# A change to a kernel

A Trainium2 kernel in raw Bass. Each change is traced through the code before it is run; then its result is given, and at the end why.

## The inputs

From the reference program:

~~~python
kernel_name = 'mk_sandwich_d1_jaxref_r8_712bd5'
~~~

The reference program's inputs, by name, type and shape:

~~~text
L0_attn_feature: float32 [4, 1024, 128]
L0_attn_wq_w: float32 [128, 128]
L0_attn_wq_b: float32 [128]
L0_attn_w2_w: float32 [128]
L0_attn_w2_b: float32 [1]
L0_attn_ln_g: float32 [128]
L0_attn_ln_b: float32 [128]
L0_ffn_Wq: float32 [128, 128]
L0_ffn_bq: float32 [128]
L0_ffn_Wk: float32 [128, 128]
L0_ffn_bk: float32 [128]
L0_ffn_Wv: float32 [128, 128]
L0_ffn_bv: float32 [128]
L0_ffn_Wo: float32 [128, 128]
L0_ffn_bo: float32 [128]
L0_ffn_Wg: float32 [128, 8]
L0_ffn_bg: float32 [8]
L0_ffn_W1: float32 [8, 128, 512]
L0_ffn_b1: float32 [8, 512]
L0_ffn_W2: float32 [8, 512, 128]
L0_ffn_b2: float32 [8, 128]
L0_ffn_g1: float32 [128]
L0_ffn_be1: float32 [128]
L0_ffn_g2: float32 [128]
L0_ffn_be2: float32 [128]
~~~

## The kernel

This version passes the check below. Parts that the changes do not touch are left out, as marked.

~~~python
from contextlib import ExitStack
import numpy as np
import concourse.bass as bass
from concourse import mybir
F32 = mybir.dt.float32
BF16 = mybir.dt.bfloat16
U32 = mybir.dt.uint32
I32 = mybir.dt.int32
ALU = mybir.AluOpType
ACT = mybir.ActivationFunctionType
AX = mybir.AxisListType
P = 128
B, T, D = 4, 1024, 128
WIN = 64
L = 32
NK = T // L
NC = NK - WIN // L
ROW = WIN + 1
H, HD = 16, 8
HP = H // 2
E, FF = 8, 512
# ... lines 22 to 34 left out
NORMED = NC - 3
MAGIC = 0x5f3759df
CAP = 1e30
FORE = 6
FROM = L - FORE
SHORT = L - 2
def window_attention(nc, io, xt, w, stacks, s_weights, moe_dram, x1_dram, h_dram):
    ctx = ExitStack()
    with ctx:
        def sb(name, shape, dt=F32):
            return ctx.enter_context(nc.sbuf_tensor(name, shape, dt))
        def ps(name, shape, dt=F32):
            return ctx.enter_context(nc.psum_tensor(name, shape, dt))
        def sem(name):
# ... lines 49 to 55 stand in the diff
        b0 = sb("b0", [P, 1])
        b0_row = sb("b0_row", [P, FORE + L])
        zero_row = sb("zero_row", [P, FORE + L])
        stats = sb("stats", [P, NK, 6])
        mv = sb("mv", [P, NK, 2])
        std = sb("std", [P, NK])
# ... lines 62 to 71 stand in the diff
        tab0 = sb("tab0", [P, 2, FORE + WIN + L])
        tab = sb("tab", [P, 2, 2, WIN + L])
        row = sb("row", [P, 2, 2, ROW])
        nmax = sb("nmax", [P, 2])
        ex = sb("ex", [P, 4, ROW])
        z = sb("z", [P, 4])
# ... lines 78 to 81 left out
        y = sb("y", [P, 2, D])
        y_junk = sb("y_junk", [P, 6, D])
        y_sum, y_sq, y_mean, y_guess, y_half, y_rstd, y_shift = (
            sb(n, [P, 3]) for n in ("y_sum", "y_sq", "y_mean", "y_guess", "y_half", "y_rstd", "y_shift"))
        y_var = sb("y_var", [P, 3])
        pf = ps("pf", [P, 2, 4 * P])
        pq = ps("pq", [P, 2, 4 * P])
        p_s = ps("p_s", [P, 512])
        p_g = ps("p_g", [P, 512])
        p_v = ps("p_v", [P, 512])
# ... lines 92 to 105 stand in the diff
                                                   sem("s_new"), sem("s_coef"))
# ... lines 107 to 115 stand in the diff
        block = ctx.enter_context(nc.Block())
        def taking(c):
            return [(n, c - n) for n in range(3) if 0 <= c - n < NORMED]
        def sums(c):
            return sum(len(taking(i)) for i in range(c + 1))
        def rounds(c):
# ... lines 122 to 125 left out
        def _(sp):
            for b in range(B):
# ... lines 128 to 132 left out
            sp.dma_start(b0[:, :], io["w2_b"].rearrange("(d a) -> d a", a=1).broadcast_to((P, 1))).then_inc(s_w, 16)
            sp.dma_start(g_row[:, :], io["ln_g"].rearrange("(a d) -> a d", a=1).broadcast_to((P, D))).then_inc(m_w, 16)
            sp.dma_start(b_row[:, :], io["ln_b"].rearrange("(a d) -> a d", a=1).broadcast_to((P, D))).then_inc(m_w, 16)
# ... lines 136 to 138 left out
            sp.dma_start(xs_dram.rearrange("j p d -> p j d"), blank[:, :].unsqueeze(1).broadcast_to((P, NT, D)))\
                .then_inc(s_weights, 16)
            for par in range(2):
                r = 64 * par + M_ROW
                sp.dma_start(stacks["ks"][r:r + 2, :, :],
                             stacks["ones"][:, :].unsqueeze(1).broadcast_to((2, HP, T))).then_inc(s_weights, 16)
            sp.wait_ge(s_weights, loaded + 32 + 16)
            for k in range(NORMED):
                sp.wait_ge(m_x1, k + 1)
                for b in range(B):
                    q = slice(L * b, L * b + L)
                    sp.dma_start(x1_dram[b].rearrange("(k j) d -> j k d", j=L)[:, k, :], x[q, k, :]).then_inc(m_out, 16)
                sp.wait_ge(m_h, k + 1)
                for b in range(B):
                    q = slice(L * b, L * b + L)
                    sp.dma_start(h_dram[b].rearrange("(k j) d -> j k d", j=L)[:, k, :], f[q, k, :]).then_inc(m_out, 16)
            sp.wait_ge(m_out, 16 * 2 * B * NORMED)
        @block.gpsimd
        def _(pool):
            nc.gpsimd.memset(eps[:, :], EPS).then_inc(s_const, 1)
            nc.gpsimd.memset(zero_row[:, :], 0.0).then_inc(s_const, 1)
            nc.gpsimd.memset(ident[:, :], 0.0).then_inc(s_ident, 1)
# ... lines 161 to 181 stand in the diff
            def link(ins):
                links[0] += 1
                ins.then_inc(m_pool, 1)
                pool.wait_ge(m_pool, links[0])
            def applied(c):
                for n, k in taking(c - 1):
                    if n == 0:
                        pool.wait_ge(m_norm, normed(c) - (1 if (1, k - 1) in taking(c - 1) else 0))
                        link(nc.gpsimd.tensor_tensor(y[:, k % 2, :], y[:, k % 2, :], g_row[:, :], ALU.mult))
# ... lines 191 to 194 left out
            def factors(c):
                n = len(taking(c))
                pool.wait_ge(m_sum, sums(c))
                nc.gpsimd.tensor_scalar(y_mean[:, :], y_sum[:, :], -1.0 / D, None, ALU.mult).then_inc(m_mean, 1)
                pool.wait_ge(m_sq, sums(c))
                link(nc.gpsimd.tensor_scalar(y_var[:, :], y_sq[:, :], 1.0 / D, EPS, ALU.mult, ALU.add))
                link(nc.gpsimd.tensor_scalar(y_guess[:, :].bitcast(I32), y_var[:, :].bitcast(I32), -0.5, float(MAGIC), ALU.mult,
                                             ALU.add))
                link(nc.gpsimd.tensor_scalar(y_var[:, :], y_var[:, :], -0.5, None, ALU.mult))
                for i in range(3):
                    link(nc.gpsimd.tensor_tensor(y_half[:, :], y_guess[:, :], y_guess[:, :], ALU.mult))
                    link(nc.gpsimd.tensor_tensor(y_half[:, :], y_half[:, :], y_var[:, :], ALU.mult))
                    link(nc.gpsimd.tensor_scalar(y_half[:, :], y_half[:, :], 1.5, None, ALU.add))
                    link(nc.gpsimd.tensor_tensor((y_rstd if i == 2 else y_guess)[:, :], y_guess[:, :], y_half[:, :], ALU.mult))
                nc.gpsimd.tensor_tensor(y_shift[:, :], y_mean[:, :], y_rstd[:, :], ALU.mult).then_inc(m_shift, 1)
            def gated(c):
                pool.wait_ge(m_tanh, c + 1)
                link(nc.gpsimd.tensor_tensor(y[:, c % 2, :], y[:, c % 2, :], f[:, c, :], ALU.mult))
                nc.gpsimd.tensor_tensor(y[:, c % 2, :], y[:, c % 2, :], f[:, c, :], ALU.add).then_inc(m_y, 1)
            nc.gpsimd.memset(y_sum[:, :], 0.0).then_inc(m_zero, 1)
            nc.gpsimd.memset(y_sq[:, :], 1.0).then_inc(m_zero, 1)
# ... lines 216 to 244 stand in the diff
            act.wait_ge(s_const, 2)
            nc.scalar.activation(std[:, :], mv[:, :, 1], ACT.Sqrt, bias=eps[:, :]).then_inc(s_std, 1)
            for g in range(8):
                act.wait_ge(s_ft, g + 1)
                if g >= 2:
                    act.wait_ge(s_pq, g - 1)
                if g == 2:
                    act.wait_ge(s_vt0, 2)
                nc.scalar.copy(ft[:, g % 2, :], pf[:, g % 2, :]).then_inc(s_ftc, 1)
# ... lines 254 to 258 left out
            def gate(c):
                if c > 1:
                    act.wait_ge(m_x1, c - 1)
                    act.sem_inc(s_pace_act, 1)
                act.wait_ge(s_vall, c + 1)
                nc.scalar.activation(y[:, c % 2, :], v_all[:, c + 1, :], ACT.Tanh).then_inc(m_tanh, 1)
# ... lines 265 to 268 left out
                act.wait_ge(m_mean, rounds(c))
                nc.scalar.activation(y_junk[:, 3 + n, :], source(n, k), ACT.Square, bias=y_mean[:, n:n + 1],
                                     accum_out=y_sq[:, n:n + 1]).then_inc(m_sq, 1)
            def norm(n, k, c):
                act.wait_ge(m_shift, rounds(c - 1))
                nc.scalar.activation(f[:, k, :] if n == 2 else source(n, k), source(n, k), ACT.Identity,
# ... lines 275 to 289 stand in the diff
                    if c or r:
                        act.sem_inc(s_pace_act, 1)
# ... lines 292 to 313 stand in the diff
                dve.wait_ge(s_x[b], 16)
            for k in range(NK):
                nc.vector.bn_stats(stats[:, k, :], x[:, k, :]).then_inc(s_stats, 1)
            for k in range(NK):
                dve.wait_ge(s_stats, k + 1)
                nc.vector.bn_aggr(mv[:, k, :], stats[:, k, :]).then_inc(s_mv, 1)
# ... lines 320 to 322 left out
            for k in range(NK):
                nc.vector.tensor_scalar(f[:, k, :], x[:, k, :], mv[:, k, 0:1], rstd[:, k:k + 1], ALU.subtract,
                                        ALU.mult).then_inc(s_f, 1)
            dve.wait_ge(s_w, 64)
            for g in range(8):
                dve.wait_ge(s_pq, g + 1)
# ... lines 329 to 336 stand in the diff
            nc.vector.memset(bdg[:, :, :], 0.0).then_inc(s_init, 1)
            dve.wait_ge(s_ident, 2)
            dve.wait_ge(s_const, 2)
            nc.vector.tensor_scalar(b0_row[:, :], zero_row[:, :], b0[:, :], None, ALU.add).then_inc(s_init, 1)
            dve.wait_ge(s_init, 6)
            for b in range(B):
                q = slice(L * b, L * b + L)
                for u in range(2):
# ... lines 345 to 351 stand in the diff
            def divided(to, g0, g1, n, done):
                nc.vector.scalar_tensor_tensor(to, rz[:, n % 4:n % 4 + 1].unsqueeze(1).broadcast_to((P, g1 - g0, 1)),
                                               1.0 / CAP, raw[:, g0:g1].unsqueeze(2), ALU.max, ALU.mult)\
                    .then_inc(done, 1)
            def coefficients(n):
                c, r = n // L, n % L
                dve.wait_ge(s_raw, 2 * n + 2)
                divided(tab[:, c % 2, :, r + WIN:r + ROW], 1, 3, n, s_coef)
            def shuffled(m, c, q, start):
                src = tab0[:, c % 2, start:start + ROW]
# ... lines 362 to 367 left out
            def next_table(c):
                dve.wait_ge(s_scores, c + 2)
                nc.vector.tensor_scalar(tab0[:, (c + 1) % 2, 0:WIN], p_s[:, 0:WIN], b0[:, :], None, ALU.add)\
                    .then_inc(s_table, 1)
            def next_products(c, i):
                if i == 0:
                    dve.wait_ge(s_fill, c + 1)
                    dve.sem_inc(s_pace, 1)
                    dve.wait_ge(s_table, c + 3)
                else:
                    dve.wait_ge(s_next, FORE * c + i)
                products(4, FROM + i, tab0[:, (c + 1) % 2, i:i + ROW], s_raw_next)
            def next_score(c, i):
                dve.wait_ge(s_raw_next, FORE * c + i + 1)
                divided(tab0[:, (c + 1) % 2, WIN + i:ROW + i].unsqueeze(2), 4, 5, FROM + i, s_next)
            nc.vector.tensor_copy(tab0[:, 0, WIN:], b0_row[:, :]).then_inc(s_table, 1)
            dve.wait_ge(s_table, 1)
            dve.sem_inc(s_pace, 1)
            dve.wait_ge(s_scores, 1)
            nc.vector.tensor_scalar(tab0[:, 0, FORE:FORE + WIN], p_s[:, 0:WIN], b0[:, :], None, ALU.add)\
                .then_inc(s_table, 1)
            dve.wait_ge(s_table, 2)
            dve.sem_inc(s_pace, 1)
            nc.vector.stream_shuffle(row[:, 0, 1, :], tab0[:, 0, FORE:FORE + ROW], [0] * L).then_inc(s_row, 1)
            shuffled(1, 0, 1, FORE)
            dve.wait_ge(s_row, 1)
            nc.vector.reduce_max(nmax[:, 0:1], row[:, 0, 1, :], AX.X, negate=True).then_inc(s_max, 1)
            dve.wait_ge(s_bdc, 1)
            for c in range(NC):
                more = c < NC - 1
                for r in range(L):
                    n = L * c + r
                    final = n == NC * L - 1
# ... lines 401 to 414 left out
                    if r < SHORT:
                        products(0, n, tab0[:, c % 2, FORE + r:FORE + r + ROW], s_raw_score)
# ... lines 417 to 420 left out
                    if not final:
                        dve.wait_ge(s_raw_new, n + 1)
                        dve.sem_inc(s_pace, 1)
                        dve.wait_ge(s_rz, n + 1)
                        divided(row[:, (n + 1) % 2, 1, WIN - 1:WIN].unsqueeze(2), 3, 4, n, s_new)
                    if more and r == L - 3:
                        next_score(c, 1)
                    if more and r == L - 1:
                        next_score(c, 5)
                    if r < SHORT:
                        dve.wait_ge(s_raw_score, m)
                        divided(tab0[:, c % 2, FORE + r + WIN:FORE + r + ROW].unsqueeze(2), 0, 1, n, s_score)
                    if more and r == L - 4:
# ... lines 434 to 440 stand in the diff
                        dve.wait_ge(s_coef, n)
                    products(1, n, tab[:, c % 2, 0, r:r + ROW], s_raw)
                    if more and r == L - 2:
                        next_score(c, 4)
                    products(2, n, tab[:, c % 2, 1, r:r + ROW], s_raw)
                    if more and r == L - 3:
                        next_score(c, 2)
                    if r < SHORT:
                        dve.wait_ge(s_score, m)
                        dve.sem_inc(s_pace, 1)
                        shuffled(n + 2, c, r + 2, FORE + r + 1)
                    elif more:
                        dve.wait_ge(s_next, FORE * c + FORE - L + 1 + r)
                        dve.sem_inc(s_pace, 1)
                        shuffled(n + 2, c + 1, r + 2 - L, FORE + r + 1 - L)
                    if more and r == FROM + 1:
                        next_table(c)
                    if more and r == L - 4:
                        next_score(c, 0)
                    if more and r == L - 3:
# ... lines 461 to 467 stand in the diff
            pe.wait_ge(s_ident, 2)
            for g in range(8):
                pe.wait_ge(s_f, 4 * g + 4)
                if g >= 2:
                    pe.wait_ge(s_ftc, g - 1)
                for k in range(4):
                    ins = nc.tensor.transpose(pf[:, g % 2, P * k:P * k + P], f[:, 4 * g + k, :], ident[:, :])
                ins.then_inc(s_ft, 1)
                pe.wait_ge(s_ftc, g + 1)
# ... lines 477 to 515 stand in the diff
            ins.then_inc(s_pv, 1)
def middle(nc, io, xt, x1_dram, h_dram):
    ctx = ExitStack()
    with ctx:
        def sb(name, shape, dt=F32):
            return ctx.enter_context(nc.sbuf_tensor(name, shape, dt))
        def sem(name):
            return ctx.enter_context(nc.semaphore(name))
        x, f, eps = xt["x"], xt["f"], xt["eps"]
        y = xt["v_all"][:, 1:, :]
# ... lines 526 to 528 left out
        starts = (NORMED, NORMED + 3, NK)
        G, REST = len(starts) - 1, NK - NORMED
# ... lines 531 to 534 left out
        def ks(g):
            return slice(starts[g], starts[g + 1])
        def chunks(g):
            return range(starts[g], starts[g + 1])
        def done(n, g):
            return REST * n + starts[g + 1] - NORMED
        def wide(t, g):
            return t[:, :].unsqueeze(1).broadcast_to((P, len(chunks(g)), D))
# ... lines 543 to 549 left out
        def _(sp):
            def out(to, batches, src, g):
                for b in range(batches):
                    q = slice(L * (b % B), L * (b % B) + L)
                    sp.dma_start(to[b].rearrange("(k j) d -> j k d", j=L)[:, ks(g), :], src[q, ks(g), :])\
                        .then_inc(m_out, 16)
            def first(g):
                sp.wait_ge(m_res, g + 1)
                out(x1_dram, B, x, g)
            def second(g):
                sp.wait_ge(m_norm, done(2, g))
                out(h_dram, B, f, g)
            pipelined(first, second)
            sp.wait_ge(m_out, 16 * 2 * B * G)
# ... lines 564 to 579 left out
        def _(pool):
            for g in range(G):
                pool.wait_ge(m_norm, done(0, g))
                nc.gpsimd.tensor_tensor(y[:, ks(g), :], y[:, ks(g), :], wide(g_row, g), ALU.mult).then_inc(m_scaled, 1)
        @block.vector
        def _(dve):
            for n in range(3):
                def statistics(g):
                    if n == 0:
                        dve.wait_ge(m_tanh, g + 1)
                        nc.vector.scalar_tensor_tensor(y[:, ks(g), :], y[:, ks(g), :], 1.0, f[:, ks(g), :], ALU.add,
                                                       ALU.mult).then_inc(m_y, 1)
# ... lines 592 to 605 left out
                    for k in chunks(g):
                        dve.wait_ge(m_stats, REST * n + k - NORMED + 1)
                        nc.vector.bn_aggr(mv[:, k, :], stats[:, k, :]).then_inc(m_var, 1)
                def factors(g):
# ... lines 610 to 612 left out
                    nc.vector.scalar_tensor_tensor(shift[:, ks(g)], mv[:, ks(g), 0], -1.0, rstd[:, ks(g)], ALU.mult,
                                                   ALU.mult).then_inc(m_shift, 1)
                pipelined(statistics, factors)
def constants(ctx, nc):
    def sb(name, shape, dt=F32):
        return ctx.enter_context(nc.sbuf_tensor(name, shape, dt))
    w = {n: sb(f"w_{n}", [P, D]) for n in ("Wq", "Wk", "Wv", "Wo")}
    w["Wg"] = sb("w_Wg", [P, E])
    w["W1"] = sb("w_W1", [P, E, FF])
    w["W2"] = sb("w_W2", [P, E, FC, D])
    w["b2"] = sb("w_b2", [E, D])
    w["b1"] = sb("w_b1", [E * FC, P])
    w["bqk"] = sb("w_bqk", [1, 4, D])
    for n in ("bv", "bo", "g1", "be1", "g2", "be2"):
        w[n] = sb(f"w_{n}", [P, D])
# ... lines 628 to 630 left out
def load_constants(sp, w, io, arrived):
# ... lines 632 to 640 left out
    for k, n in enumerate(("bq", "bk")):
        pairs += [(to[:, 2 * k, :], row(n))]
        pairs += [(of[:, 2 * k + 1, :, t, :], halves(n)[:, :, 1 - t, :]) for t in range(2)]
    pairs += [(w[n][:, :], row(n).broadcast_to((P, D))) for n in ("bv", "bo", "g1", "be1", "g2", "be2")]
    pairs += [(w["bg"][:, :], row("bg").broadcast_to((P, E))), (w["cos"][:, :], io["cos"]), (w["sin"][:, :], io["sin"])]
# ... lines 646 to 683 left out
def order(s):
    attn, moe, last = s < B, s > 0, s == B - 1
# ... lines 686 to 743 left out
    halves = in_turn(READY if moe else FIRST_READY, HP if last else HP + READY)
# ... lines 745 to 776 left out
    for u in range(HP * QT):
# ... lines 778 to 783 left out
        yield "B", hp, kt, 0
# ... lines 785 to 803 left out
        yield "B", hp, kt, 1
# ... lines 805 to 822 left out
        if not last:
# ... lines 824 to 850 left out
        self.pair, self.prior = pair, prior
# ... lines 852 to 857 left out
PER_BATCH = {"A": 2 * QT * HP, "B": 2 * QT * HP, "HS": NG}
def pair_index(x, s):
    if x[0] in ("A", "B"):
        return 2 * QT * HP * max(s, 0) + 2 * QT * x[1] + 2 * x[2] + x[3]
    return NG * (s - 1) + x[1] if x[0] == "HS" else FC * x[1] + x[2]
def passes(engine, steps_of):
    pairs = []
    def one(steps, s, ring, n):
        for x in steps:
# ... lines 867 to 872 left out
            if x[0] in ("A", "B", "HS", "HH"):
# ... lines 874 to 878 left out
    for s in range(B):
        n = one(order(s), s, "main", n)
    one(order(B), B, "late", 0)
NORMS = [(1, 0)] + [x for s in range(2, B + 1) for x in ((s, 0), (s - 1, 1), (s - 1, 2))] + [(B, 1), (B, 2)]
AFFINE = [x for x in NORMS if x[1] < 2]
def second_layer(nc, io, w, stacks, ident, eps, x1_dram, h_dram, parts_dram, moe_dram):
    ctx = ExitStack()
    with ctx:
        def sb(name, shape, dt=F32):
            return ctx.enter_context(nc.sbuf_tensor(name, shape, dt))
        def ps(name, shape, dt=F32):
            return ctx.enter_context(nc.psum_tensor(name, shape, dt))
        def sem(name):
            return ctx.enter_context(nc.semaphore(name))
        ks, qs = stacks["ks"], stacks["qs"]
        wp = sb("wp", [P, 2, D])
# ... lines 895 to 907 left out
        ao = sb("ao", [P, QT, D])
        aot = sb("aot", [P, T])
        hr = sb("hr", [P, QT, D])
        xr, xa2, acc = sb("xr", [P, QT, D]), sb("xa", [P, 2, QT, D]), sb("acc", [P, QT, D])
# ... lines 912 to 915 left out
        cmp8, tiles_of, upto, base = sb("cmp8", [P, E, E]), sb("tiles_of", [P, E]), sb("upto", [P, E]), sb("base", [P, E])
# ... lines 917 to 921 left out
        yg = sb("yg", [P, 2, QT, D])
# ... lines 923 to 928 left out
        xs, xst, ys, hq = (hid_all[:, FC * T + QT * D * i:FC * T + QT * D * (i + 1)] for i in range(4))
# ... lines 930 to 945 left out
        s_pace, s_pace_act, s_pace_pool = sem("s_pace2"), sem("s_pace_act2"), sem("s_pace_pool")
# ... lines 947 to 956 left out
        s_s2, s_exp, s_pv, s_oc, s_rc = sem("s_s2"), sem("s_exp"), sem("s_pv"), sem("s_oc"), sem("s_rc")
# ... lines 958 to 971 left out
        def tokens(t):
            return slice(HALF * t, HALF * t + HALF)
        def tile(q):
            return slice(P * q, P * q + P)
        def wide(t, n=QT):
            return t[:, :].unsqueeze(1).broadcast_to((P, n, t.shape[1]))
# ... lines 978 to 996 left out
        def split(engine, compute, k, t, s, fills):
# ... lines 998 to 1001 left out
            for fill in fills:
                taken(engine, fill)
                engine.sem_inc(s_pace, 1)
            compute.tensor_tensor(full[:, :], rot[:, 0, :], rot[:, 1, :], ALU.add).then_inc(s_r, 1)
            engine.wait_ge(s_r, n + 1)
            engine.sem_inc(s_pace, 1)
# ... lines 1008 to 1011 left out
            engine.sem_inc(s_pace, 1)
# ... lines 1013 to 1016 left out
        def _(sp):
            at = {}
            def wait(semaphore, n):
                sp.wait_ge(semaphore, n)
                sp.sem_inc(s_pace, 1)
            def step(x, s, fill):
# ... lines 1023 to 1031 left out
                elif name == "PO":
# ... lines 1033 to 1036 left out
                    for n, part in enumerate(CHOSEN[x[1]]):
                        to = parts_dram[x[1]][:, HD * n:HD * n + HD, :]
                        sp.dma_start(to, parts[:, x[1], part, :]).then_inc(s_po[x[1]], 16)
                elif name == "ST":
# ... lines 1041 to 1044 left out
                    if not starts:
                        wait(s_pv, 64 * (nb - 1) + 16 * (g + 1))
                    for par in range(2):
                        rows = slice(64 * par, 64 * par + M_ROW)
                        for k, to in enumerate((qs, ks)):
# ... lines 1050 to 1052 left out
                elif name == "MT":
                    hp = x[1]
                    wait(free, fill.turn() + 1)
                    for k, rows in enumerate((m_hi, m_lo)):
# ... lines 1057 to 1083 left out
        def _(pool):
            nc.gpsimd.iota(expert[:, :], [[1, E]], base=0, channel_multiplier=0,
                           allow_small_or_imprecise_dtypes=True).then_inc(s_iota, 1)
            nc.gpsimd.iota(tiles_at[:, :], [[1, NT]], base=0, channel_multiplier=0,
                           allow_small_or_imprecise_dtypes=True).then_inc(s_iota, 1)
            nc.gpsimd.iota(steps8[:, :], [[P, QT]], base=0, channel_multiplier=0,
# ... lines 1090 to 1094 left out
            nc.gpsimd.affine_select(out=upper[:, :], in_=upper[:, :], compare_op=ALU.is_ge, fill=0.0, base=-1,
                                    pattern=[[1, P]], channel_multiplier=-1).then_inc(s_iota, 1)
            nc.gpsimd.affine_select(out=lower[:, :, :], in_=lower[:, :, :], compare_op=ALU.is_ge, fill=0.0, base=0,
                                    pattern=[[1, E], [-1, E]], channel_multiplier=0).then_inc(s_iota, 1)
            at = {}
            def step(x, s, fill):
# ... lines 1101 to 1104 left out
                elif name == "Y" and x[2] % 4 == 3:
                    half = x[2] // 4
                    taken(pool, at["B2", half])
                    pool.sem_inc(s_pace_pool, 1)
# ... lines 1109 to 1114 left out
                elif name == "SC":
                    q = x[1]
                    if q == 0:
                        pool.wait_ge(l_affine, 2 * AFFINE.index((s, 0)) + 2)
                        pool.sem_inc(s_pace_pool, 1)
                        if s > 1:
                            for i in range(2):
                                pool.wait_ge(s_xs[i], group_loads(s - 1, NG - 2 + i))
                                pool.sem_inc(s_pace_pool, 1)
                        pool.wait_ge(s_slots, s)
                        pool.sem_inc(s_pace_pool, 1)
# ... lines 1126 to 1132 left out
                elif name == "WC":
                    g = x[1]
                    pool.wait_ge(s_experts, s)
                    pool.sem_inc(s_pace_pool, 1)
# ... lines 1137 to 1140 left out
                    pool.sem_inc(s_pace_pool, 1)
# ... lines 1142 to 1145 left out
                elif name == "YG":
                    q = x[1]
                    if q == 0:
                        pool.wait_ge(s_added, 2 * (s - 1))
                        pool.sem_inc(s_pace_pool, 1)
                        pool.wait_ge(s_hs, NG * s)
                        pool.sem_inc(s_pace_pool, 1)
                        for i in range(2):
                            pool.wait_ge(s_ys[i], group_loads(s, NG - 2 + i))
                            pool.sem_inc(s_pace_pool, 1)
# ... lines 1156 to 1163 left out
        def _(act):
            at = {}
            def step(x, s, fill):
# ... lines 1167 to 1169 left out
                if name == "PRE":
                    filled(act, fill)
                    nc.scalar.copy(cols[:, :], bank[:, 0:4 + E * FC]).then_inc(free, 1)
                elif name == "B":
                    hp, kt, t = x[1:]
                    if t == 0 and not (zeroth and hp == 0 and kt < 2):
                        act.wait_ge(s_pv, 64 * s + 8 * hp + kt - 1)
                        act.sem_inc(s_pace_act, 1)
# ... lines 1178 to 1180 left out
                elif name == "HH":
                    e, f = x[1:]
                    if e < 2 and f == 0:
                        for i in range(2):
                            act.wait_ge(s_ys[i], group_loads(B - 1, NG - 2 + i))
                            act.sem_inc(s_pace_act, 1)
# ... lines 1187 to 1189 left out
                elif name == "HS":
# ... lines 1191 to 1194 left out
                    if end:
                        taken(act, end)
                        act.sem_inc(s_pace_act, 1)
                    act.wait_ge(s_bias, s)
                    act.sem_inc(s_pace_act, 1)
# ... lines 1200 to 1205 left out
                elif name == "XS":
                    n = len(in_group(x[1]))
                    filled(act, fill)
                    nc.scalar.copy(xst[:, x[1] % 2, 0:n * P], bank[:, 0:n * P]).then_inc(free, 1)
                elif name in ("HT", "AT", "XT"):
                    filled(act, fill)
                    to = {"HT": ht, "AT": aot, "XT": xt}[name]
                    nc.scalar.copy(to[:, tokens(x[1])], bank[:, :]).then_inc(free, 1)
                elif name == "CT":
                    if s > 1:
                        act.wait_ge(s_added, 2 * (s - 1))
                        act.sem_inc(s_pace_act, 1)
                    filled(act, fill)
                    nc.scalar.copy(ct[:, tokens(x[1])], bank[0:E, :]).then_inc(free, 1)
                elif name == "B2":
                    filled(act, fill)
                    nc.scalar.copy(acc[:, 4 * x[1]:4 * x[1] + 4, :],
# ... lines 1223 to 1231 left out
        def _(dve):
            nc.vector.memset(va[:, :, :, HD:], 1.0).then_inc(s_setup, 1)
            nc.vector.memset(p_o[:, :], 0.0).then_inc(s_setup, 1)
            for k, n in enumerate(("Wq", "Wk")):
# ... lines 1236 to 1239 left out
            def statistics(n, xa, h):
# ... lines 1241 to 1243 left out
                for q in quads:
                    dve.wait_ge(l_stats, QT * n + q + 1)
                    dve.sem_inc(s_pace, 1)
                    nc.vector.bn_aggr(mv[:, q, :], stats[:, q, :]).then_inc(l_var, 1)
            def normed(n, xa, h):
# ... lines 1249 to 1252 left out
                for q in range(4 * h, 4 * h + 4):
                    nc.vector.tensor_scalar(xa[:, q, :], xa[:, q, :], mv[:, q, 0:1], rstd[:, q:q + 1], ALU.subtract,
                                            ALU.mult).then_inc(l_norm, 1)
# ... lines 1256 to 1266 left out
            def per_tile(t):
                return t.unsqueeze(2).broadcast_to((P, QT, E))
            def step(x, s, fill):
# ... lines 1270 to 1293 left out
                elif name == "Y" and x[2] % 4 == 3:
# ... lines 1295 to 1298 left out
                    nc.vector.tensor_tensor(part[:, half, :, :], bank.rearrange("p (q d) -> p q d", q=4),
                                            comb[:, 4 * half:4 * half + 4, e:e + 1].broadcast_to((P, 4, D)),
                                            ALU.mult).then_inc(free, 1)
                elif name == "OC":
                    u = 8 * s + x[1]
                    dve.wait_ge(s_pv, 8 * (u + 1))
                    nc.vector.tensor_copy(o_sb[:, :], p_o[:, :]).then_inc(s_oc, 1)
                elif name == "OT":
# ... lines 1307 to 1312 left out
                    for half in range(2):
                        ins = nc.vector.tensor_tensor(
# ... lines 1315 to 1317 left out
                            rcp[:, :, half::2].unsqueeze(3).broadcast_to((P, 4, 2, HD)), ALU.mult)
# ... lines 1319 to 1326 left out
                elif name == "QK":
# ... lines 1328 to 1331 left out
                    nc.vector.scalar_tensor_tensor(rot[:, i, :], bank, cols[:, 2 * k + i:2 * k + i + 1],
                                                   w[("cos", "sin")[i]][:, tokens(t)], ALU.add,
                                                   ALU.mult).then_inc(free, 1)
# ... lines 1335 to 1353 left out
                elif name == "LNN":
# ... lines 1355 to 1359 left out
                    if k == 2:
                        dve.sem_inc(s_pace, 1)
                        dve.wait_ge(s_xr, 16 * s)
                        nc.vector.tensor_tensor(half, half, xr[:, 4 * h:4 * h + 4, :], ALU.add).then_inc(s_fin, 1)
                    else:
                        gain, bias = ((w["g1"], w["be1"]), (w["g2"], w["be2"]))[k]
                        nc.vector.tensor_tensor(half, half, wide(gain, 4), ALU.mult).then_inc(l_scale, 1)
                        dve.wait_ge(l_scale, 2 * AFFINE.index((s, k)) + h + 1)
                        nc.vector.tensor_tensor(half, half, wide(bias, 4), ALU.add).then_inc(l_affine, 1)
                elif name == "ADD" and s < B:
# ... lines 1370 to 1372 left out
                    dve.sem_inc(s_pace, 1)
# ... lines 1374 to 1401 left out
                elif name == "GB":
# ... lines 1403 to 1406 left out
                    dve.sem_inc(s_pace, 1)
                    for q in range(QT):
                        nc.vector.max(top[:, q, :], prob[:, q, :]).then_inc(s_sum, 1)
                elif name == "GC":
                    for q in range(QT):
                        dve.wait_ge(s_sum, 16 * (s - 1) + q + 1)
                        dve.sem_inc(s_pace, 1)
# ... lines 1414 to 1418 left out
                    for k in range(2):
                        nc.vector.tensor_tensor(pick[:, k, :, :], wide(expert), per_tile(idx_f[:, :, k]),
                                                ALU.is_equal).then_inc(s_comb, 1)
                        nc.vector.tensor_tensor(wk[:, s % 2, k, :], top[:, :, k], mx[:, :], ALU.mult).then_inc(s_comb, 1)
                    dve.wait_ge(s_comb, 7 * (s - 1) + 4)
                    nc.vector.tensor_tensor(sel[:, :, :], pick[:, 0, :, :], pick[:, 1, :, :], ALU.add).then_inc(s_sel, 1)
                    for k in range(2):
                        nc.vector.tensor_tensor(pw[:, k, :, :], pick[:, k, :, :], per_tile(wk[:, s % 2, k, :]),
                                                ALU.mult).then_inc(s_comb, 1)
# ... lines 1428 to 1449 left out
                elif name == "RT":
# ... lines 1451 to 1456 left out
                    if s > 1:
                        for i in range(2):
                            dve.wait_ge(s_ys[i], group_loads(s - 1, NG - 2 + i))
                            dve.sem_inc(s_pace, 1)
# ... lines 1461 to 1466 left out
                elif name == "YS" and ends_group(x[1]):
                    g = x[1] // GROUP
                    n = len(in_group(g))
                    if s > 1 or g >= 2:
                        dve.wait_ge(s_ys[g % 2], group_loads(s, g) - 16)
                        dve.sem_inc(s_pace, 1)
# ... lines 1473 to 1478 left out
        def _(pe):
            at, chosen = {}, {}
            def emptied(s, fill):
                if fill.prior:
                    kind, i = fill.prior
                    pe.wait_ge({"A": s_max, "B": s_exp, "HH": s_gelu, "HS": s_gs}[kind], i + 1)
            def weigh_values(s, hp, kt):
# ... lines 1486 to 1493 left out
                ins.then_inc(s_pv, 1)
            def step(x, s, fill):
# ... lines 1496 to 1532 left out
                elif name == "MT":
                    hp = x[1]
                    pe.wait_ge(s_nm, 8 * b + hp + 1)
                    nc.tensor.transpose(bank[0:2 * QT, 0:P], nm[:, hp % 2, :, :].rearrange("p r q -> p (r q)"),
                                        ident[:, :]).then_inc(full_bank, 1)
# ... lines 1538 to 1646 left out
def program(nc, io):
# ... lines 1648 to 1652 left out
    with ctx:
        ident = ctx.enter_context(nc.sbuf_tensor("ident", [P, P], F32))
# ... lines 1655 to 1689 left out
~~~

## The check

Each version is built for the chip and then run in the instruction-level simulator with its race detector on. The run must end, and the outputs must be finite and agree with the reference within bounds. A version can fail by a data race, a semaphore race, a deadlock, NaN or inf, wrong values, a read of memory that it has not written, or a refusal by the build. The simulator fills memory that was never written with NaN and refuses most reads of bytes that still belong to an earlier tile.

## Change 1, to the kernel above

~~~diff
--- before.py
+++ after.py
@@ -49,7 +49,6 @@
             return ctx.enter_context(nc.semaphore(name))
         f, v_all, x = xt["f"], xt["v_all"], xt["x"]
         ident, eps = xt["ident"], xt["eps"]
-        mask = sb("mask", [P, B, L])
         wq = sb("wq", [P, D])
         bq = sb("bq", [P, 1])
         w2 = sb("w2", [P, 1])
@@ -62,10 +61,7 @@
         rstd = sb("rstd", [P, NK])
         ft = sb("ft", [P, 2, 4 * P])
         qt = sb("qt", [P, NK + 1, P])
-        qn = sb("qn", [P, P])
-        vt1 = sb("vt1", [P, P])
-        vt2 = sb("vt2", [P, P])
-        vr = sb("vr", [P, D])
+        vt = sb("vt", [P, 2, P])
         blank = sb("blank", [P, D])
         bdg = sb("bdg", [P, 2, P])
         bdc = sb("bdc", [P, 2, P])
@@ -92,14 +88,13 @@
         p_t = ps("p_t", [P, 512])
         s_x = [sem(f"s_x{b}") for b in range(B)]
         s_w = sem("s_w")
-        s_const, s_ident, s_mask = sem("s_const"), sem("s_ident"), sem("s_mask")
+        s_const, s_ident = sem("s_const"), sem("s_ident")
         s_stats, s_mv, s_std, s_rstd, s_f = sem("s_stats"), sem("s_mv"), sem("s_std"), sem("s_rstd"), sem("s_f")
         s_ft, s_ftc, s_pq, s_qt = sem("s_ft"), sem("s_ftc"), sem("s_pq"), sem("s_qt")
         s_init = sem("s_init")
         s_pace, s_pace_act = sem("s_pace"), sem("s_pace_act")
         s_vt0 = sem("s_vt0")
         s_stacks = sem("s_stacks")
-        s_qn = sem("s_qn")
         s_table = sem("s_table")
         s_scores = sem("s_scores")
         s_row, s_max, s_exp, s_rz, s_new, s_coef = (sem("s_row"), sem("s_max"), sem("s_exp"), sem("s_rz"),
@@ -107,9 +102,9 @@
         s_raw, s_raw_score, s_score, s_raw_new = sem("s_raw"), sem("s_raw_score"), sem("s_score"), sem("s_raw_new")
         s_clear, s_fill = sem("s_clear"), sem("s_fill")
         s_raw_next, s_next = sem("s_raw_next"), sem("s_next")
-        s_bdc, s_pv, s_vr, s_vall, s_pt, s_vt2, s_vt1, s_g, s_bdg = (
-            sem("s_bdc"), sem("s_pv"), sem("s_vr"), sem("s_vall"), sem("s_pt"), sem("s_vt2"), sem("s_vt1"),
-            sem("s_g"), sem("s_bdg"))
+        s_bdc, s_pv, s_last, s_vall, s_pt, s_vt, s_g, s_bdg = (
+            sem("s_bdc"), sem("s_pv"), sem("s_last"), sem("s_vall"), sem("s_pt"), sem("s_vt"), sem("s_g"),
+            sem("s_bdg"))
         m_w, m_out, m_pool, m_zero = sem("l_w"), sem("l_out"), sem("l_pool"), sem("l_zero")
         m_tanh, m_y, m_sum, m_mean, m_sq, m_shift, m_norm, m_affine, m_x1, m_h = (
             sem(n) for n in ("l_tanh", "l_y", "l_sum", "l_mean", "l_sq", "l_shift", "l_norm", "l_affine", "l_x1", "l_h"))
@@ -161,21 +156,12 @@
             pool.wait_ge(s_ident, 1)
             nc.gpsimd.affine_select(out=ident[:, :], in_=ident[:, :], compare_op=ALU.not_equal, fill=1.0, base=0,
                                     pattern=[[-1, P]], channel_multiplier=1).then_inc(s_ident, 1)
-            nc.gpsimd.memset(mask[:, :, :], 1.0).then_inc(s_mask, 1)
-            pool.wait_ge(s_mask, 1)
-            nc.gpsimd.affine_select(out=mask[:, :, :], in_=mask[:, :, :], compare_op=ALU.is_ge, fill=0.0, base=0,
-                                    pattern=[[-L, B], [0, L]], channel_multiplier=1).then_inc(s_mask, 1)
-            pool.wait_ge(s_mask, 2)
-            nc.gpsimd.affine_select(out=mask[:, :, :], in_=mask[:, :, :], compare_op=ALU.is_ge, fill=0.0, base=L - 1,
-                                    pattern=[[L, B], [0, L]], channel_multiplier=-1).then_inc(s_mask, 1)
-            pool.wait_ge(s_mask, 3)
+            pool.wait_ge(s_ident, 2)
             pool.wait_ge(s_f, 2)
             nc.gpsimd.tensor_copy(v_all[:, 0, :], f[:, 1, :]).then_inc(s_init, 1)
             nc.gpsimd.tensor_copy(v_all[:, 1, :], f[:, 0, :]).then_inc(s_vall, 1)
             nc.gpsimd.memset(bdc[:, 1, :], 0.0).then_inc(s_init, 1)
             nc.gpsimd.tensor_copy(bdc[:, 0, :], ident[:, :]).then_inc(s_bdc, 1)
-            pool.wait_ge(s_qt, 1)
-            nc.gpsimd.tensor_copy(qn[:, :], qt[:, 2, :]).then_inc(s_qn, 1)
             nc.gpsimd.memset(stacks["ones"][:, :], 1.0).then_inc(s_stacks, 1)
             nc.gpsimd.memset(blank[:, :], 0.0).then_inc(s_stacks, 1)
             links = [0]
@@ -216,29 +202,11 @@
             pool.wait_ge(m_zero, 2)
             pool.wait_ge(m_w, 32)
             for c in range(NC):
-                pool.wait_ge(s_vr, c + 1)
-                pool.sem_inc(s_pace, 1)
-                nc.gpsimd.tensor_copy(v_all[:, c + 2, :], vr[:, :]).then_inc(s_vall, 1)
-                pool.wait_ge(s_scores, c + 1)
-                pool.sem_inc(s_pace, 1)
-                nc.gpsimd.tensor_copy(vt2[:, :], vt1[:, :]).then_inc(s_vt2, 1)
-                nc.gpsimd.tensor_copy(qn[:, :], qt[:, c + 3, :]).then_inc(s_qn, 1)
-                if c:
-                    pool.wait_ge(s_bdc, c + 1)
-                    nc.gpsimd.memset(tab[:, (c + 1) % 2, :, WIN:], 0.0).then_inc(s_clear, 1)
-                nc.gpsimd.tensor_copy(tab0[:, (c + 1) % 2, WIN:], b0_row[:, :]).then_inc(s_fill, 1)
                 applied(c)
                 if c < NORMED:
                     gated(c)
                 if taking(c):
                     factors(c)
-                pool.wait_ge(s_coef, L * (c + 1))
-                pool.wait_ge(s_pv, c + 1)
-                for g in range(2):
-                    last = nc.gpsimd.tensor_tensor(
-                        bdc[:, g, :].rearrange("p (b j) -> p b j", b=B),
-                        tab[:, c % 2, g, WIN:].unsqueeze(1).broadcast_to((P, B, L)), mask[:, :, :], ALU.mult)
-                last.then_inc(s_bdc, 1)
         @block.scalar
         def _(act):
             act.wait_ge(s_mv, NK)
@@ -275,15 +243,19 @@
                                      bias=y_shift[:, n:n + 1], scale=y_rstd[:, n:n + 1]).then_inc(m_h if n == 2 else m_norm, 1)
             def between(r, c):
                 for n, k in taking(c - 1):
-                    if r == (2, 4, 5)[n]:
+                    if r == (4, 6, 8)[n]:
                         norm(n, k, c)
-                if r == 7 and c < NORMED:
+                if r == 13 and c < NORMED:
                     gate(c)
                 for n, k in taking(c):
-                    if r == (14, 8, 13)[n]:
+                    if r == (18, 14, 15)[n]:
                         total(n, k)
-                    if r == (18, 16, 17)[n]:
+                    if r == (21, 19, 20)[n]:
                         square(n, k, c)
+            def blocks(c, b):
+                act.wait_ge(s_coef, L * (c + 1))
+                q = slice(L * b, L * b + L)
+                nc.scalar.copy(bdc[q, :, q], tab[q, c % 2, :, WIN:]).then_inc(s_bdc, 1)
             for c in range(NC):
                 for r in range(L):
                     act.wait_ge(s_max, L * c + r + 1)
@@ -292,22 +264,30 @@
                         act.wait_ge(s_new, L * c + r)
                     nc.scalar.activation(ex[:, r % 4, :], row[:, r % 2, 1, :], ACT.Exp, bias=nmax[:, r % 2:r % 2 + 1],
                                          accum_out=z[:, r % 4:r % 4 + 1]).then_inc(s_exp, 1)
-                    if r == 3:
-                        act.wait_ge(s_vall, c + 1)
-                        act.sem_inc(s_pace_act, 1)
+                    if c and r < B:
+                        blocks(c - 1, r)
+                    if r == 5:
                         act.wait_ge(s_pv, c + 1)
-                        nc.scalar.copy(vr[:, :], p_v[:, 0:D]).then_inc(s_vr, 1)
-                    if r == 6:
-                        act.wait_ge(s_vt2, c + 1)
-                        act.sem_inc(s_pace_act, 1)
+                        nc.scalar.copy(v_all[:, c + 2, :], p_v[:, 0:D]).then_inc(s_vall, 1)
+                    if r == 7:
                         act.wait_ge(s_pt, c + 1)
-                        nc.scalar.copy(vt1[:, :], p_t[:, 0:P]).then_inc(s_vt1, 1)
+                        nc.scalar.copy(vt[:, (c + 1) % 2, :], p_t[:, 0:P]).then_inc(s_vt, 1)
                     if 9 <= r < 9 + B:
                         act.wait_ge(s_g, c + 1)
                         q = slice(L * (r - 9), L * (r - 9) + L)
                         nc.scalar.copy(bdg[q, :, q], p_g[q, 0:2 * P].rearrange("p (g i) -> p g i", g=2)[:, :, q])\
                             .then_inc(s_bdg, 1)
+                    if r == 16:
+                        nc.scalar.copy(tab0[:, (c + 1) % 2, WIN:], b0_row[:, :]).then_inc(s_fill, 1)
+                    if r == 17 and c:
+                        act.wait_ge(s_bdc, 1 + B * c)
+                        act.sem_inc(s_pace_act, 1)
+                        act.wait_ge(s_scores, c + 1)
+                        nc.scalar.copy(tab[:, (c + 1) % 2, :, WIN:],
+                                       zero_row[:, 0:L].unsqueeze(1).broadcast_to((P, 2, L))).then_inc(s_clear, 1)
                     between(r, c)
+            for b in range(B):
+                blocks(NC - 1, b)
         @block.vector
         def _(dve):
             for b in range(B):
@@ -329,8 +309,8 @@
                 nc.vector.tensor_scalar(qt[:, 4 * g:4 * g + 4, :], pq[:, g % 2, :].rearrange("p (k i) -> p k i", k=4),
                                         bq[:, :], w2[:, :], ALU.add, ALU.mult).then_inc(s_qt, 1)
                 if g == 0:
-                    nc.vector.tensor_copy(vt1[:, :], ft[:, 0, 0:P]).then_inc(s_vt0, 1)
-                    nc.vector.tensor_copy(vt2[:, :], ft[:, 0, P:2 * P]).then_inc(s_vt0, 1)
+                    nc.vector.tensor_copy(vt[:, 0, :], ft[:, 0, 0:P]).then_inc(s_vt0, 1)
+                    nc.vector.tensor_copy(vt[:, 1, :], ft[:, 0, P:2 * P]).then_inc(s_vt0, 1)
                     dve.wait_ge(s_vt0, 2)
             nc.vector.memset(qt[:, NK, :], 0.0).then_inc(s_init, 1)
             nc.vector.memset(tab[:, :, :, :], 0.0).then_inc(s_init, 1)
@@ -345,7 +325,6 @@
                     for g in range(2):
                         nc.vector.tensor_copy(tab[q, u, g, L * g:L * g + L], ident[q, q]).then_inc(s_init, 1)
             dve.wait_ge(s_init, 22)
-            dve.wait_ge(s_mask, 3)
             def products(slot, n, other, done):
                 nc.vector.scalar_tensor_tensor(junk[:, slot, :], ex[:, n % 4, :], CAP, other, ALU.min, ALU.mult,
                                                accum_out=raw[:, slot:slot + 1]).then_inc(done, 1)
@@ -434,7 +413,7 @@
                         next_products(c, 0)
                     if more and r == L - 3:
                         next_products(c, 2)
-                    if c and not r:
+                    if c > 1 and not r:
                         dve.wait_ge(s_clear, c - 1)
                         dve.sem_inc(s_pace, 1)
                     if n:
@@ -461,7 +440,7 @@
                         next_products(c, 3)
             coefficients(NC * L - 1)
             dve.wait_ge(s_pv, NC + 1)
-            nc.vector.tensor_copy(v_all[:, NC + 2, :], p_v[:, 0:D]).then_inc(s_vr, 1)
+            nc.vector.tensor_copy(v_all[:, NC + 2, :], p_v[:, 0:D]).then_inc(s_last, 1)
         @block.tensor
         def _(pe):
             pe.wait_ge(s_w, 64)
@@ -477,39 +456,40 @@
                 if g >= 2:
                     pe.wait_ge(s_qt, g - 1)
                 nc.tensor.matmul(pq[:, g % 2, :], wq[:, :], ft[:, g % 2, :], start=True, stop=True).then_inc(s_pq, 1)
-            pe.wait_ge(s_qn, 1)
+            pe.wait_ge(s_qt, 8)
             pe.wait_ge(s_vt0, 2)
             for b in range(B):
                 q = slice(L * b, L * b + L)
-                for g, vt in enumerate((vt1, vt2)):
-                    ins = nc.tensor.matmul(p_s[q, L * g:L * g + L], qn[:, q], vt[:, q], start=True, stop=True)
+                for g in range(2):
+                    ins = nc.tensor.matmul(p_s[q, L * g:L * g + L], qt[:, 2, q], vt[:, g, q], start=True, stop=True)
             ins.then_inc(s_scores, 1)
             pe.wait_ge(s_init, 22)
             for c in range(NC):
-                pe.wait_ge(s_bdc, c + 1)
+                pe.wait_ge(s_bdc, 1 + B * c)
                 pe.wait_ge(s_vall, c + 1)
                 for g in range(2):
                     ins = nc.tensor.matmul(p_v[:, 0:D], bdc[:, g, :], v_all[:, c + g, :], start=g == 0, stop=g == 1)
                 ins.then_inc(s_pv, 1)
-                pe.wait_ge(s_vr, c + 1)
-                nc.tensor.transpose(p_t[:, 0:P], vr[:, :], ident[:, :]).then_inc(s_pt, 1)
-                pe.wait_ge(s_vt1, c + 1)
-                pe.wait_ge(s_qn, c + 2)
-                for g, vt in enumerate((vt2, vt1)):
-                    ins = nc.tensor.matmul(p_g[:, P * g:P * g + P], vt[:, :], qn[:, :], start=True, stop=True)
+                pe.wait_ge(s_vall, c + 2)
+                nc.tensor.transpose(p_t[:, 0:P], v_all[:, c + 2, :], ident[:, :]).then_inc(s_pt, 1)
+                pe.wait_ge(s_vt, c + 1)
+                for g in range(2):
+                    ins = nc.tensor.matmul(p_g[:, P * g:P * g + P], vt[:, (c + g) % 2, :], qt[:, c + 3, :], start=True,
+                                           stop=True)
                 ins.then_inc(s_g, 1)
                 pe.wait_ge(s_bdg, B * (c + 1))
                 pe.wait_ge(s_table, c + 2)
                 for b in range(B):
                     q = slice(L * b, L * b + L)
-                    nc.tensor.matmul(p_s[q, 0:FORE], qn[:, q], vt2[:, L * b + FROM:L * b + L], start=True, stop=True)
-                    nc.tensor.matmul(p_s[q, FORE:FORE + L], qn[:, q], vt1[:, q], start=True, stop=True)
+                    nc.tensor.matmul(p_s[q, 0:FORE], qt[:, c + 3, q], vt[:, c % 2, L * b + FROM:L * b + L], start=True,
+                                     stop=True)
+                    nc.tensor.matmul(p_s[q, FORE:FORE + L], qt[:, c + 3, q], vt[:, (c + 1) % 2, q], start=True, stop=True)
                 pe.wait_ge(s_coef, L * c + FROM)
                 for g in range(2):
                     ins = nc.tensor.matmul(p_s[:, FORE + L:WIN], bdg[:, g, :], tab[:, c % 2, g, WIN:WIN + FROM],
                                            start=g == 0, stop=g == 1)
                 ins.then_inc(s_scores, 1)
-            pe.wait_ge(s_bdc, NC + 1)
+            pe.wait_ge(s_bdc, 1 + B * NC)
             pe.wait_ge(s_vall, NC + 1)
             for g in range(2):
                 ins = nc.tensor.matmul(p_v[:, 0:D], bdc[:, g, :], v_all[:, NC + g, :], start=g == 0, stop=g == 1)
~~~

### Trace

**Step 1: the diff in order.**
- Allocations: `mask`, `qn`, `vt1`, `vt2`, `vr` go. `vt` [P,2,P] arrives, so SBUF shrinks.
- Semaphores: `s_mask`, `s_qn`, `s_vr`, `s_vt1`, `s_vt2` go. `s_last`, `s_vt` arrive.
- Pool setup: mask building goes, `wait_ge(s_ident, 2)` arrives, the `qn` copy goes.
- Pool loop: copies of `v_all`, `vt2`, `qn`, clearing of `tab`, filling of `tab0` and building of `bdc` all leave.
- ACT `between`: the r positions move. `blocks` writes `bdc`. New copies write `v_all`, `vt`, `tab0` and `tab`.
- DVE: `vt` seeds, `s_clear` condition, no mask wait, `s_last`.
- PE: waits `s_qt` 8 and `1 + B*c`, reads `v_all`, `vt`, `qt` directly.

**Step 2: `bdc` contents.** The mask used to zero the off-diagonal blocks on each write. Now `bdc[q, :, q]` writes only four 32x32 blocks. Who makes the rest zero? `memset(bdc[:, 1, :], 0.0)` covers g=1. `tensor_copy(bdc[:, 0, :], ident)` covers g=0, and the identity is zero off its diagonal blocks. The first block write replaces the whole of each diagonal block. Source `tab[q, c % 2, :, WIN:]` is [32,2,32], as is the destination. Partition starts are 0, 32, 64, 96 on both sides.

**Step 3: `s_bdc` counts.** Pool gives 1, ACT gives 4 per chunk. PE at c=0 needs 1. At c=1 it needs 5, after `blocks(0, 0..3)` at ACT r=0..3. At c=29 it needs 117, and the tail needs 121, met by the four calls after the loop. Could ACT's first increment meet the waits for 1? `blocks(0, 0)` follows `act.wait_ge(s_pv, 1)` at c=0, r=5, which PE raises after its wait, and `s_coef` 32, which DVE raises after `dve.wait_ge(s_bdc, 1)`. Both waits are therefore past, and pool's increment came first.

**Step 4: `bdc` and `tab` hazards.** Write after read on `bdc`: `blocks(c-1)` runs in ACT chunk c, and ACT waited `s_pv >= c` in chunk c-1, which marks matmul c-1 complete. The tail has `s_pv >= 30` from chunk 29. Read after write on `tab`: `s_coef >= L*c` covers all 32 coefficients of chunk c-1.

**Step 5: the clear.** At c, r=17 ACT zeroes `tab[(c+1)%2]`, the slot of chunk c-1. Its readers are:
- `blocks(c-1)`: closed by `wait_ge(s_bdc, 1 + B * c)`.
- PE in iteration c-1: its `s_scores` increment makes c+1, exactly the value waited for.
- DVE products of chunk c-1: `coefficients` waits `s_raw`, and ACT has waited `s_coef` L*c.

The next user is DVE chunk c+1, which waits `s_clear >= c`. Clear number c is made in chunk c, so c=2 waits for 1. At c=1 the old wait was for 0, and slot 1 is still zero from the initial memset. `zero_row[:, 0:L]` is covered by `act.wait_ge(s_const, 2)`.

**Step 6: the fill.** At c, r=16 ACT writes `tab0[(c+1)%2, WIN:]`, 38 columns, the width of `b0_row`. Pool used to wait `s_scores` here and ACT does not. Is a DVE read of chunk c-1 still open? The last `products(0, ...)`, r=29, is followed by `s_raw_score`, `divided`, a wait on `s_score`, then the shuffle. The reduction giving `s_max` reads that row, and ACT has waited `s_max >= L*c+17`. `next_table(c)` writes columns 0:WIN, disjoint from the fill. `next_products(c, 0)`, r=28, waits `s_fill >= c+1`. The lines inside `shuffled` are left out, but its initial counterpart shows row, wait, maximum. `b0_row` is ordered by DVE's `s_init` waits ahead of `s_max`. The removed wait was not what protected this slot.

**Step 7: `vt` parity.** Seeds: slot 0 is chunk 0, slot 1 is chunk 1, matching `vt1`, `vt2` in the first scores. Chunk c writes slot (c+1)%2 with the transpose of `v_all[c+2]`.
- c=0: slot 1 gets token chunk 1, slot 0 keeps chunk 0. Old `vt2` was chunk 0 and `vt1` chunk 1, so `(c + g) % 2` and the two score reads agree.
- c=1: slot 0 gets chunk 2, and the older slot 1 is read for g=0. Right.
- c=29: slot 0 is new, slot 1 older.

Does ACT overwrite slot (c-1)%2 while PE still reads it for iteration c-1? ACT waits `s_pt >= c+1`, raised by a later PE instruction. The Trainium skill's TensorE page says matmuls start and complete in program order, so the earlier reads are done.

**Step 8: `v_all` and PSUM.** `s_vall`: pool 1, then ACT c+2 in chunk c. PE's transpose waits c+2 and its next value matmul needs the same, so `p_v` is read before it is rewritten. `p_t` is protected by `s_vt`, `p_g` by `s_bdg`, `p_s` by `s_table`. The tail needs `s_vall` 31 = 1+30, reached. In `window_attention` the only writer of `v_all[:, 32, :]` is DVE, after `s_pv` 31. `gate(c)` reads `v_all[c+1]` with wait c+1, satisfied by pool at c=0 and by the previous chunk later. ACT's first increment follows `s_pv` 1, so it cannot meet PE's wait for 1.

**Step 9: `qt`.** PE waits `s_qt` 8 before reading `qt[:, 2]`. `qt[:, c + 3]` reaches index 32 at c=29, zeroed under `s_init` 22, which PE waits for.

**Step 10: cycles.** In ACT chunk c: exp r=0, then `s_coef` L*c. DVE produces that in iteration n=L*c, needing exp n but no printed later ACT work. Blocks r=0..3 release PE's `s_pv`, r=5 gives `s_vall`, r=7 gives `s_vt`, r=9..12 give `s_bdg`. The clear at r=17 needs only PE iteration c-1. DVE's `next_table` at r=27 needs coefficient count L*c+26, produced by r=26. No loop closes.

**Step 11: layer norm order.** Norms stay in order 0,1,2 at 4,6,8, and the gate at 13 precedes totals. Totals keep order 1,2,0 (14,15,18) and squares 1,2,0 (19,20,21). Pool's count adjustment on `m_norm` rests on the norms' order.

Pool now runs free of `s_coef`. Does `factors(c)` overwrite `y_rstd` too soon? It waits `m_sum` for chunk c, whose totals follow the norms on ACT. `y_sq` is read by a linked op before the next `m_mean`. Does ACT accumulate before pool's zeroing? The body of `total` is left out. The first square waits `m_mean`, after pool's `m_zero` wait. Total 0 takes y, which pool finishes in `gated(0)`, also after it; its wait line is not printed, but the old first total likewise depended on that data.

**Step 12: weighing.** No printed line yields a fault. The riskiest new access is ACT's `tab0` fill without the score wait, closed by `act.wait_ge(s_max, L * c + r + 1)` behind DVE's `s_score` wait. Next is the `vt` overwrite, closed by `act.wait_ge(s_pt, c + 1)`. What remains is hidden lines around `total` and the rewritten positions. The forecast is a pass.

Verdict before the run: it passes the check (chance of passing: 87 in 100).

### Result

The version passed the check. It also gave the right result on a Trainium2 chip.

## Why change 1 passed

A near version failed with a data race:

~~~text
RaceCondition: Single-core race (core 0)
READ(ident) without proper synchronization with prior op WRITE(ident) which is Pool instruction #9, but this READ is only synchronized with Pool instructions through #7.
Prior Instruction I-375 :  PL TensorScalarAffineSelect out=[dt.float32@ident_set:[[128, 128], [1, 128]]] in=[R[Pool_val_1065353216_376], dt.float32@ident_set:[[128, 128], [1, 128]]] base=0 pattern=[[-1, 128]] channel_multiplier=1 compare_op=AluOpType.not_equal fill_value=nan  update:S[s_ident]++1
Current Instruction I-382 :  PL TensorCopy out=[dt.float32@bdc_set:[[256, 128], [1, 128]]] in=[dt.float32@ident_set:[[128, 128], [1, 128]]]  update:S[s_bdc]++1
~~~

From that version to this one:

~~~diff
--- before.py
+++ after.py
@@ -157,4 +157,5 @@
             nc.gpsimd.affine_select(out=ident[:, :], in_=ident[:, :], compare_op=ALU.not_equal, fill=1.0, base=0,
                                     pattern=[[-1, P]], channel_multiplier=1).then_inc(s_ident, 1)
+            pool.wait_ge(s_ident, 2)
             pool.wait_ge(s_f, 2)
             nc.gpsimd.tensor_copy(v_all[:, 0, :], f[:, 1, :]).then_inc(s_init, 1)
~~~

The easiest place to break is setup on Pool. `affine_select` writes `ident`, and `nc.gpsimd.tensor_copy(bdc[:, 0, :], ident[:, :])` reads it on the same engine. The code between them used to build `mask`, and its last line, `pool.wait_ge(s_mask, 3)`, waited for a later Pool instruction. That wait ordered the copy after the `ident` write, although its name concerned only the mask. The change removes the mask and the wait together, then adds `pool.wait_ge(s_ident, 2)`, the exact count that the `affine_select` brings.

The near version lacks only that line. Its message names the pair: I-375 writes `ident` as Pool instruction #9, and I-382 reads it while synchronized only through #7. The remaining printed Pool wait on `s_ident` is for 1, which covers the memset and not the select. `pool.wait_ge(s_f, 2)` does not cover it either, as the message shows.

The deciding rule comes from the message: program order on Pool does not count as synchronization. The GPSIMD skill page warns only of a read of partitions that a different core wrote. Both operands here span 128 partitions from the same start, so each core reads its own share. Harm on a chip from the missing wait is therefore doubtful, and no chip run of the near version is shown.

The moved `bdc`, `tab`, `v_all` and `vt` writes have waits of their own, such as `act.wait_ge(s_bdc, 1 + B * c)`. The `tab0` fill has none and rests on the round's `act.wait_ge(s_max, L * c + r + 1)`.

The trace in hindsight. The forecast was right, but the riskiest place went untested. Step 1 lists "`wait_ge(s_ident, 2)` arrives", and step 2 checks the contents of the `ident` copy without its order. Steps 3 to 8 close the moved ACT writes with sound counts: 117 at c=29, 121 in the tail, `s_clear >= c` in chunk c+1.

Step 10 is false in "needs only PE iteration c-1": the clear also waits `s_bdc` for `1 + B * c`, raised by ACT's own four block copies. No cycle follows.

Steps 6 and 11 rested partly on left-out lines, the bodies of `shuffled` and `total`. The pass settles in the simulator that these give no race there. Step 12 ranks the `tab0` fill as riskiest; the near run shows that the `ident` read depended on a single new line.

To carry over. When a block on Pool is removed together with its waits, list every later access that those waits also ordered, here the copy from `ident`, and find the wait or explicit drain that now covers each earlier instruction.
